# A change to a kernel

A Trainium2 kernel in raw Bass. Each change is traced through the code before it is run; then its result is given, and at the end why.

## The inputs

The reference program's inputs, by name, type and shape:

~~~text
x: float32 [1, 128, 256]
ctx_768: float32 [1, 12544, 192]
L0_xattn_Wq: float32 [256, 256]
L0_xattn_bq: float32 [256]
L0_xattn_Wk: float32 [192, 256]
L0_xattn_bk: float32 [256]
L0_xattn_Wv: float32 [192, 256]
L0_xattn_bv: float32 [256]
L0_xattn_W1: float32 [256, 512]
L0_xattn_b1: float32 [512]
L0_xattn_W2: float32 [512, 256]
L0_xattn_b2: float32 [256]
L0_attn_c_attn_w: float32 [256, 768]
L0_attn_c_attn_b: float32 [768]
L0_attn_c_proj_w: float32 [256, 256]
L0_attn_c_proj_b: float32 [256]
L0_ffn_Wg: float32 [256, 8]
L0_ffn_bg: float32 [8]
L0_ffn_W1: float32 [8, 256, 1024]
L0_ffn_b1: float32 [8, 1024]
L0_ffn_W2: float32 [8, 1024, 256]
L0_ffn_b2: float32 [8, 256]
L1_xattn_Wq: float32 [256, 1024]
L1_xattn_Wk: float32 [192, 1024]
L1_xattn_Wv: float32 [192, 1024]
L1_xattn_Wo: float32 [1024, 256]
L1_xattn_bo: float32 [256]
L1_attn_W: float32 [256, 256]
L1_ffn_router_kernel_DE: float32 [256, 8]
L1_ffn_kernel_gating_EDF: float32 [8, 256, 512]
L1_ffn_kernel_up_EDF: float32 [8, 256, 512]
L1_ffn_kernel_down_EFD: float32 [8, 512, 256]
~~~

## The kernel

This version passes the check below. Parts that the changes do not touch are left out, as marked.

~~~python
from contextlib import ExitStack
import numpy as np
import concourse.bass as bass
from concourse import mybir
F32 = mybir.dt.float32
F16 = mybir.dt.float16
ALU = mybir.AluOpType
ACT = mybir.ActivationFunctionType
AX = mybir.AxisListType
P = 128
EPS = 1e-5
H = 16
VS = 32.0
EXP_SHIFT = 8 * 0.6931471805599453
VS16 = float(np.array([VS, VS], np.float16).view(np.float32)[0])
class Settle:
    def __init__(self, engine, sem):
        self.engine, self.sem, self.n = engine, sem, 0
# ... lines 19 to 22 left out
def bc(ap, axis, shape):
    return ap.unsqueeze(axis).to_broadcast(shape)
def by_rows(region, a, n):
    return region[:, 0:a * n].rearrange("p (a n) -> p a n", a=a)
def perceiver_kernel(nc, d, out):
# ... lines 28 to 34 left out
    CH = 7
    NCH = NT // CH
    assert NT % CH == 0
    CW = CH * C
    MAXC = 448
    MAXB = 2
    CLEN = CH * P
    assert CLEN == MAXB * MAXC
    CB = C - P
    NF, NF1 = F0 // P, F1 // P
    with ExitStack() as ctx:
        def sb(name, shape, dt):
            return ctx.enter_context(nc.sbuf_tensor(name, shape, dt))
        def sem(name):
            return ctx.enter_context(nc.semaphore(name))
# ... lines 50 to 53 left out
        q_max, q_one, q_two = (q_all[:, n, :] for n in range(3))
# ... lines 55 to 58 left out
        stage = sb("stage", [P, 4 * CW], F32)
# ... lines 60 to 65 left out
        wv16 = sb("wv16", [P, 4, 1024], F16)
        v16 = sb("v16", [P, 2 * 8 * 130], F16)
        cp = wv16[:, 0:2, :].rearrange("p a n -> p (a n)").bitcast(F32).rearrange("p (k n) -> p k n", k=4)
        W = sb("W", [P, 15680], F32)
        ctx32 = [W[:, 1536 + n * CW:1536 + (n + 1) * CW] for n in range(3)]
        x = sb("x_tok", [P, D], F32)
        xn = sb("xn", [P, D], F32)
        xnT = sb("xnT", [P, 2, P], F32)
        att = sb("att", [P, 1024], F32)
        ident = sb("ident", [P, P], F32)
        ident16 = sb("ident16", [P, P], F16)
# ... lines 77 to 82 stand in the diff
        minus_half = sb("minus_half", [P, 1], F32)
# ... lines 84 to 93 stand in the diff
        ld_ctx = [sem(f"ld_ctx{n}") for n in range(3)]
        ld_cp = sem("ld_cp")
        ld_keys = [sem(f"ld_keys{n}") for n in range(2)]
# ... lines 97 to 102 stand in the diff
        COLS_IN, TAIL_IN, GATE_IN = 6 * 16, 13 * 16, 15 * 16
        EARLY = 40
        PROJ_IN = (16, 4 * 16)
# ... lines 106 to 109 left out
        constants, rows_blank, keys_const = sem("constants"), sem("rows_blank"), sem("keys_const")
# ... lines 111 to 117 left out
        q_projected, q_read, q_hi, q_low, q_placed = (
            sem(n) for n in ("q_projected", "q_read", "q_hi", "q_low", "q_placed"))
        wk_scaled, wk_made, wv_made = sem("wk_scaled"), sem("wk_made"), sem("wv_made")
        max_scored, max_reduced, max_copied, max_merged, maxima_made, shift_made, shift_turned, rows_made = (
            sem(n) for n in ("max_scored", "max_reduced", "max_copied", "max_merged", "maxima_made", "shift_made",
                             "shift_turned", "rows_made"))
        late_scored, late_reduced = sem("late_scored"), sem("late_reduced")
# ... lines 125 to 154 left out
        def row_select(name):
            return ident[0:8, BR[name]:BR[name] + 1].to_broadcast([8, P])
        class XA:
            pass
        L0, L1 = XA(), XA()
        L0.n, L0.dh, L0.hp, L0.inner = 0, 16, 8, 256
        L0.wq, L0.wk, L0.wv = W[:, 0:512], W[:, 512:1024], W[:, 1024:1536]
        L0.wk16 = wv16[:, :, 256:512]
        L0.wv_low = wv16[:, 3, 0:256], wv16[:, 3, 512:768]
        L0.running = W[:, 5568:7360].bitcast(F16).rearrange("p (h k) -> p h k", h=H // 4)
# ... lines 165 to 171 stand in the diff
        L1.wv_low = wv16[:, 3, :], q_max[:, 0:1024]
        L1.wk16 = spare.rearrange("p (a n) -> p a n", a=4)
        L1.running = W[:, 8960:14336].bitcast(F16).rearrange("p (h k) -> p h k", h=H // 2)
        L1.k_parts = ([p16_flat[:, n * CLEN:(n + 1) * CLEN] for n in range(4)]
                      + [W[:, 14784 + 448 * n:14784 + 448 * (n + 1)].bitcast(F16) for n in range(2)])
        L1.copied = [r.bitcast(F16) for r in (att[:, 0:672], W[:, 7168:7840], W[:, 7840:8512])]
        L1.dram = dram("keys1_hi", (1024, M)), dram("keys1_low", (1024, M))
        L1.apart, L1.shift_rows = 1, slice(64, 96)
        L0.merge_after, L1.merge_after = 2, 1
        def low_after(L, b):
            return 3 if L is L0 and b % 2 and b < L0.nB - 1 else 2
        for L in (L0, L1):
            L.nI = L.inner // P
            L.nB = NCH * L.nI
        L0.k0, L1.k0 = 0, L0.nB
        L0.ng, L1.ng = 1, 2
        for L in (L0, L1):
# ... lines 189 to 193 left out
        L0.gw, L1.gw = 256, 512
# ... lines 195 to 200 left out
        def wview(off, a, b):
            return W[:, off:off + a * b].rearrange("p (a b) -> p a b", a=a)
        def v_tile(n):
            w = 8 * L1.vw
# ... lines 205 to 211 stand in the diff
        shift_hi, shift_pair = small[:, 176:184].bitcast(F16), small[:, 144:176]
        ORDER0 = "pair ab keys1 pair lo values pair values values pair keys0 values".split()
        def heads_of(L, u):
            h = u // (L.hp // 2) * L.hp + u % (L.hp // 2)
            return h, h + L.apart
        def turns_of0():
            turns = [("ab", 0, 0), ("lo", 0, 0), ("keys", 0, 0)]
            for c in range(NCH):
                h = u = 0
                for kind in ORDER0:
                    if kind == "pair":
# ... lines 223 to 242 left out
        TURNS = (turns_of0(), turns_of1())
        def banks_of0():
            places, before, last, n_one = [], [], {}, 0
            for i, (kind, n, h) in enumerate(TURNS[0]):
                if kind == "max":
                    own = (4, 5) if is_direct(L0, h) else (2, 3)
                elif kind == "keys":
                    own = 0, 1
                elif kind == "ab":
                    own, n_one = (6, 7), 0
                else:
                    own, n_one = (6 + n_one % 2,), n_one + 1
# ... lines 255 to 274 left out
        for L in (L0, L1):
# ... lines 276 to 293 left out
        def part_stores(L, c, g=0):
            last = L.k0 + L.place[c, (g + 1) * (L.nI // L.ng) - 1]
            return [16 * ((last - n) // 3 + 1) for n in range(3)]
        def turn_left(L, i, bank):
            kind, n, h = TURNS[L.n][i]
# ... lines 299 to 310 left out
        KW0_HOMES = stage[:, 0:3584], W[:, 1536:5120]
        KW0 = [r[:, 1792 * k:1792 * (k + 1)].bitcast(F16).rearrange("p (s k) -> p s k", s=4)
               for r in KW0_HOMES for k in range(2)]
        p_whole = [r[:, 1024 * k:1024 * (k + 1)] for r in (p16_flat.bitcast(F32), W[:, 5568:7616]) for k in range(2)]
        VW0, G0 = L0.dh + 1, H // 2
        VT0 = G0 * VW0
        VROW = CH * VT0 + 16
        VPARTS = ((0, 2), (2, 4), (4, 5), (5, CH))
        v_out = spare[:, 0:4 * VROW].bitcast(F32).rearrange("p (g n) -> p g n", g=2)
        v_in = [W[:, 11840 + n * VROW:11840 + (n + 1) * VROW] for n in range(3)]
        values_dram = dram("values0", (NCH, P, 2, VROW), F32)
        O0_BANK, T0_BANK = 6, 7
        PAIRS0 = NT // 2
        assert NT % 2 == 0
        late_keys = [W[:, CLEN // 2 * n:CLEN // 2 * (n + 1)].bitcast(F16) for n in range(3)]
# ... lines 326 to 332 stand in the diff
            g, c = n // NCH, n % NCH
            return g * PAIRS0 + -(-(c + 1) * CH // 2)
        LATE_PLACES = 3
        def late_upto(p, place):
# ... lines 337 to 342 stand in the diff
               for n in range(2)]
        O1_BANK = 5
        def s_bank(i):
# ... lines 346 to 419 left out
        def sync(sp):
            def load_blocks(s, region, src):
                a, n = src.shape[0] // P, src.shape[1]
                sp.dma_start(by_rows(region, a, n), src.rearrange("(a p) n -> p a n", p=P)).then_inc(s, 16)
            def load_split(s, region, src):
                n = src.shape[1]
                sp.dma_start(region[:, 0:n], src[0:P, :]).then_inc(s, 16)
                sp.dma_start(region[0:CB, n:2 * n], src[P:C, :]).then_inc(s, 16)
# ... lines 428 to 433 left out
            def store_keys(L, b):
                c, i = L.blocks[b]
                n = L.k0 + b
                rows, ks = slice(i * P, (i + 1) * P), slice(c * CLEN, (c + 1) * CLEN)
                sp.wait_ge(keys_hi, n + 1)
                sp.dma_start(L.dram[0][rows, ks], k_part(L, b, 0)).then_inc(st_hi[n % 3], 16)
                sp.wait_ge(keys_low, n + 1)
                sp.dma_start(L.dram[1][rows, ks], k_part(L, b, 1)).then_inc(st_low[n % 3], 16)
            def wait_stores(L, c, g=0):
                for n, value in enumerate(part_stores(L, c, g)):
                    sp.wait_ge(st_hi[n], value)
                    sp.wait_ge(st_low[n], value)
            def load_keys0(n):
                g, c = n // NCH, n % NCH
# ... lines 448 to 456 stand in the diff
                    sp.wait_ge(late_scored, LATE_PER_CHUNK * (c - 2))
                sp.dma_start(late_keys[c % 3], L0.dram[0][P:2 * P, c * CLEN:(c + 1) * CLEN]).then_inc(ld_late[c % 3], 16)
            def store_values(c):
                for u, own in enumerate((slice(0, 4 * VT0), slice(4 * VT0, VROW))):
                    sp.wait_ge(values0_out, 4 * c + 2 * u + 2)
                    sp.dma_start(values_dram[c, :, :, own], v_out[:, :, own]).then_inc(st_val[u], 16)
            def load_values0(n):
# ... lines 464 to 468 left out
                sp.dma_start(v_in[n % 3], values_dram[c, :, g, :]).then_inc(ld_val[n % 3], 16)
            def load_keys1(n):
# ... lines 471 to 476 left out
                both, hi = KW1[n % 2]
                ks, rows = slice(c * CLEN, (c + 1) * CLEN), slice(g * 512, (g + 1) * 512)
                hi_rows = hi[0:64, :, :]
                for dst, part in ((both[0:64, :, :], 0), (both[64:P, :, :], 1), (hi_rows, 0)):
                    src = L1.dram[part][rows, ks].rearrange("(h p) k -> p h k", p=64)
                    if n == 1 and dst is hi_rows:
                        sp.wait_ge(maxima_made, 4)
                    sp.dma_start(dst, src).then_inc(ld_keys[n % 2], 16)
# ... lines 485 to 500 left out
            for c in range(NCH):
                for i in range(L0.nI):
                    store_keys(L0, c * L0.nI + i)
                if c + 4 < NCH:
                    load_chunk(c + 4)
# ... lines 506 to 514 stand in the diff
                    if c == 7:
                        sp.wait_ge(q_projected, 2)
                        sp.wait_ge(wv_made, 1)
# ... lines 518 to 564 left out
            for b in range(L1.nB):
                store_keys(L1, b)
                if 0 <= b - EARLY < 24:
                    if b == EARLY:
                        wait_stores(L1, 0)
                    h, part = (b - EARLY) // 3, (b - EARLY) % 3
                    both, hi = KW1[0]
                    dst = (both[0:64, h, :], both[64:P, h, :], hi[0:64, h, :])[part]
                    sp.dma_start(dst, L1.dram[part % 2][h * 64:(h + 1) * 64, 0:CLEN]).then_inc(ld_keys[0], 16)
# ... lines 574 to 592 left out
        def gpsimd(pool):
# ... lines 594 to 627 left out
            pool.memset(wv16[0:CB, 3, 512:768].bitcast(F32), 0.0).then_inc(rows_blank, 1)
            pool.wait_ge(rows_blank, 1)
# ... lines 630 to 635 left out
            pool.tensor_scalar(bk_scaled, cols[:, bk:bk + 2], VS, None, ALU.mult).then_inc(bk_made, 1)
            pool.wait_ge(bk_made, 1)
            pool.wait_ge(ld_wv, WV_IN[0])
            settle(split_weights16(L0.wv, wv16[:, :, 0:256], 256, L0.wv_low[1][CB:P, :]))
            settle(pool.memset(v_out[:, :, :], 0.0))
            for g in range(2):
# ... lines 642 to 663 stand in the diff
                pool.wait_ge(ctx_hi_cast, c + 1)
                pool.wait_ge(ctx_split, c)
                for t in range(CH):
                    ins = pool.tensor_tensor(ctx16[c % 4][:, t, C:2 * C], whole[:, t, :], ctx16[c % 4][:, t, 0:C],
                                             ALU.subtract)
                ins.then_inc(ctx_split, 1)
            pool.wait_ge(ctx_split, NCH)
# ... lines 671 to 678 stand in the diff
            pool.wait_ge(step_pe, PE_B2)
            pool.memset(q_two[CB:P, :].bitcast(F32), 0.0).then_inc(rows_blank, 1)
            pool.wait_ge(rows_blank, 2)
            pool.wait_ge(exp_summed, NE)
            pool.memset(q_max.bitcast(F32), 0.0).then_inc(rows_blank, 1)
            pool.wait_ge(rows_blank, 3)
            rsqrt_var(3)
            pool.wait_ge(wk_made, 2)
            pool.memset(KW1[0][1][CB:P, :, :].rearrange("p h k -> p (h k)").bitcast(F32), VS16).then_inc(keys_const, 1)
            pool.wait_ge(keys_const, 2)
            pool.wait_ge(q_hi, 4)
            hi, both = (t.rearrange("p (i j q) -> p i j q", i=8, j=2) for t in (q_max, q_one))
            for j in range(2):
                rows = slice(64 * j, 64 * (j + 1))
                settle(pool.tensor_copy(both[0:CB, :, j, :], hi[rows, :, j, :]))
                ins = pool.tensor_copy(both[CB:P, :, j, :], hi[rows, :, j, :])
# ... lines 695 to 701 stand in the diff
            for n in range(2):
                pool.memset(v_tile(n)[:, :, L1.dh:L1.dh + 1], 1.0)
                ins = pool.memset(v_tile(n)[:, :, L1.dh + 1:L1.dh + 2], 0.0)
            ins.then_inc(wv_made, 1)
            pool.wait_ge(wv_made, 2)
            pool.wait_ge(max_scored, n_max(L1, NCH - 1, H // 2 - 1))
            settle(pool.memset(q_max[0:CB, 0:1024].bitcast(F32), 0.0))
            pool.tensor_copy(q_max[CB:P, 0:1024], wv16[0:CB, 3, :]).then_inc(low_placed, 1)
            pool.wait_ge(low_placed, 1)
            pool.wait_ge(maxima_made, 4)
            pool.memset(KW1[1][1][CB:P, :, :].rearrange("p h k -> p (h k)").bitcast(F32), VS16).then_inc(keys_const, 1)
            pool.wait_ge(keys_const, 3)
            for e in range(SPLIT):
                pool.wait_ge(ld_exp1[e], 48)
                for n in range(3):
# ... lines 717 to 719 left out
                    pool.tensor_tensor(low, raw, hi, ALU.subtract).then_inc(w1_split, 1)
# ... lines 721 to 723 left out
        def tensor(pe):
            def mm(out_, lhsT, rhs, start, stop, **kw):
                return pe.matmul(out_, lhsT, rhs, start=start, stop=stop, **kw)
# ... lines 727 to 729 left out
            def turn_xn(k, bank):
                pe.wait_ge(ln_xn, k + 1)
                pe.transpose(ps[:, bank, 0:P], xn[:, 0:P], ident[:, :])
                pe.transpose(ps[:, bank, P:2 * P], xn[:, P:2 * P], ident[:, :]).then_inc(ln_turned, 1)
# ... lines 734 to 743 left out
            def turn_ab(c, bank, hi_left):
                c16 = ctx16[c % 4]
                hi, b = (ps[:, bank + n, :].bitcast(F16) for n in range(2))
# ... lines 747 to 763 left out
            def project_keys(L, b, bank):
# ... lines 765 to 779 left out
                for n, (k0, k1) in enumerate(banks):
                    rows = slice(n * CB, (n + 1) * CB)
# ... lines 782 to 799 left out
            def score_four(c, u, banks):
                n, e = u // 2, u % 2
                pe.wait_ge(keys_hi, 2 * c + 1)
                for r in range(4):
                    rows, h = slice(32 * r, 32 * (r + 1)), 2 * r + e
                    ins = mm(ps[:, banks[r // 2] + r % 2, 0:MAXC], q_max[rows, h * P:(h + 1) * P],
                             k_part(L0, 2 * c, 0)[rows, n * MAXC:(n + 1) * MAXC], True, True)
                    if r % 2:
                        ins.then_inc(max_scored, 1)
            def score_pair(L, c, h, banks):
                b = L.place[c, h // L.hp]
                pe.wait_ge(keys_hi, L.k0 + b + 1)
                for n in range(MAXB):
                    for j in range(2):
                        rows, hj = slice(64 * j, 64 * (j + 1)), h + j * L.apart
                        ins = mm(ps[:, banks[j] + n, 0:MAXC], q_max[rows, hj * P:(hj + 1) * P],
# ... lines 816 to 821 stand in the diff
                    hi_left = []
                    for turn, own in BEFORE[L.n][i]:
                        for left in turn_left(L, turn, own):
                            if kind == "ab" and own == bank:
                                hi_left.append(left)
# ... lines 827 to 833 stand in the diff
                        turn_lo(n, bank)
                    elif kind == "keys":
                        if L is L0 and n == 0:
                            pe.wait_ge(ld_bias, COLS_IN)
                            pe.transpose(ps[:, 3, 0:P], col_in, ident[:, :]).then_inc(cols_turned, 1)
                        project_keys(L, n, bank)
                    elif kind == "values":
                        values0(n, h, bank)
                    elif is_direct(L, h):
                        if n == 0:
                            pe.wait_ge(q_hi, 1 if L is L0 else 4)
                        if L is L1 and i == len(TURNS[1]) - 1:
                            pe.wait_ge(shift_made, 3)
                            pe.wait_ge(keys_low, L.k0 + L.nB - 1)
                            mm(ps[L.shift_rows, 0, 0:P], shift_pair, ident[:, :], True, True).then_inc(shift_turned, 1)
                        if L is L0:
                            score_four(n, h - L.apart, BANK[0][i - 1:i + 1])
                        else:
                            score_pair(L, n, h - L.apart, BANK[1][i - 1:i + 1])
                if L is L0:
                    pe.wait_ge(keys_low, L0.nB)
# ... lines 855 to 861 stand in the diff
                if g and t == 0:
                    pe.wait_ge(late_reduced, len(LATE))
# ... lines 864 to 874 stand in the diff
                pe.wait_ge(exped, i + 1)
                if t % CH == 0:
                    pe.wait_ge(ld_val[n % 3], 16 * (n // 3 + 1))
                for k in range(2):
                    for r in range(4):
# ... lines 880 to 886 stand in the diff
            def score_late(j):
                c, h, half = LATE[j]
                if j >= 3:
# ... lines 890 to 901 stand in the diff
                        while done < late_upto(p, place):
                            score_late(done)
                            done += 1
                        if place == 0 and p == 0:
                            run_on(0, 5)
# ... lines 907 to 914 stand in the diff
                            score0(p // PAIRS0, p % PAIRS0 * 2 + place)
                    if p:
                        weigh0((p - 1) // PAIRS0, (p - 1) % PAIRS0 * 2)
                        weigh0((p - 1) // PAIRS0, (p - 1) % PAIRS0 * 2 + 1)
                pe.wait_ge(outT_made, 1)
                for k in range(4):
                    ins = pe.transpose(ps[:, T0_BANK, k * P:(k + 1) * P], att[:, 512 + k * P:512 + (k + 1) * P],
                                       ident[:, :])
                ins.then_inc(outT_turned, 1)
            def score1(g, t, j):
# ... lines 925 to 927 left out
                if t % CH == 0 and j == 0:
                    pe.wait_ge(ld_keys[n % 2], 48 * (n // 2 + 1) + 21 * 16 * (1 - n % 2))
                    if n == 1:
                        pe.wait_ge(keys_const, 3)
                own = slice(t % CH * P, (t % CH + 1) * P)
                both, hi = KW1[n % 2]
# ... lines 934 to 959 left out
            def attend1():
                first_pass(L1)
                pe.wait_ge(wv_made, 2)
                pe.wait_ge(keys_const, 2)
                pe.wait_ge(keys_low, L1.k0 + L1.nB)
                for i in range(2 * NT + 1):
                    g, t = i // NT, i % NT
                    if i < 2 * NT:
# ... lines 968 to 970 left out
                            pe.wait_ge(values_made, i - 1)
                        if i == FIRST:
# ... lines 973 to 979 stand in the diff
                        for j in range(2):
                            score1(g, t, j)
                    else:
                        pe.wait_ge(att_made, 2)
                        for k in range(4):
                            ins = pe.transpose(ps[:, 3, k * P:(k + 1) * P], att[:, k * P:(k + 1) * P], ident[:, :])
                        ins.then_inc(wo_turned, 1)
                    if i == SECOND_SHIFT:
                        pe.wait_ge(shift_made, 4)
                        pe.wait_ge(low_made, 2 * i)
                        mm(ps[L1.shift_rows, (2 * i - 1) % 3, 0:P], shift_pair, ident[:, :], True,
                           True).then_inc(shift_turned, 1)
# ... lines 992 to 1036 left out
            for a in range(2):
                for j in range(2):
                    for r in range(4):
                        rows, n = slice(32 * r, 32 * (r + 1)), 2 * a + j
# ... lines 1041 to 1045 left out
            def quarter(r):
# ... lines 1047 to 1050 left out
                for i in range(4):
                    v0 = 16 * sa_head(r, i)
# ... lines 1053 to 1187 left out
            def down1(p):
# ... lines 1189 to 1193 left out
                for f in range(NF1):
                    if e < SPLIT:
                        hi, low = (t[:, f, :] for t in fuse_parts[b])
# ... lines 1197 to 1208 left out
        def scalar(act):
# ... lines 1210 to 1220 left out
            def keys_out(L, b, bank):
                n = L.k0 + b
                src, dst = ps_row[:, 512 * bank:512 * bank + CLEN], k_part(L, b, 0)
# ... lines 1224 to 1235 left out
            def copy_maxima(L, c, h, bank):
                banks = 2 if L is L0 else 3
                src = ps[:, bank:bank + banks, 0:MAXC]
                act.wait_ge(max_scored, n_max(L, c, h if L is L0 else h + 1))
                if m := N_MRG.get((L.n, c, h)):
                    if m > 3:
                        act.wait_ge(max_merged, m - 3)
                    dst = L.copied[m % 3]
                else:
                    dst = L.running[:, among(L, h), :]
                act.copy(dst.rearrange("p (n k) -> p n k", n=banks), src).then_inc(max_copied, 1)
            def values0_copy(c, u, bank):
                a, b = VPARTS[u]
                src = ps[:, bank, :].rearrange("p (g h c) -> p g h c", g=2, c=L0.dh)
                dst = v_out[:, :, a * VT0:b * VT0].rearrange("p g (h c) -> p g h c", c=VW0)
# ... lines 1251 to 1330 left out
            for r in range(4):
                act.wait_ge(sa_centred, r + 1)
                own = sa_prob[:, 4 * r:4 * (r + 1), :]
# ... lines 1334 to 1377 left out
            for j in range(2):
                rows = slice(64 * j, 64 * (j + 1))
# ... lines 1380 to 1402 left out
        def vector(dve):
# ... lines 1404 to 1408 left out
            def tt(out_, a, b, op):
                return dve.tensor_tensor(out_, a, b, op)
# ... lines 1411 to 1426 left out
            def keys_low_out(L, b, bank):
                n = L.k0 + b
                src = ps_row[:, 512 * bank:512 * bank + CLEN]
                hi, low = (k_part(L, b, part) for part in range(2))
# ... lines 1431 to 1440 left out
            def merge(L, c, h):
# ... lines 1442 to 1445 left out
                own = L.running[:, among(L, h), :]
                tt(own, own, L.copied[m % 3], ALU.max).then_inc(max_merged, 1)
            def first_pass(L):
                turns, first_maxima = TURNS[L.n], maxima1(0)
                for i in range(len(turns) + 3):
                    kind, n, h = turns[i] if i < len(turns) else ("end", 0, 0)
                    if kind == "ab":
                        dve.wait_ge(b_turned, n + 1)
                        dve.tensor_copy(ctxT_b[:, n * CLEN:(n + 1) * CLEN],
                                        ps[:, BANK0[i] + 1, :].bitcast(F16)[:, 0:CLEN]).then_inc(b_out, 1)
                        if 0 < n < POOL_SPLITS - 1:
                            split_chunk(n + 1)
                    elif kind == "lo":
                        dve.wait_ge(lo_turned, n + 1)
                        dve.tensor_copy(ctxT_a_lo[:, n * CLEN:(n + 1) * CLEN],
                                        ps[:, BANK0[i], :].bitcast(F16)[:, 0:CLEN]).then_inc(lo_out, 1)
# ... lines 1462 to 1480 left out
                    if 0 <= i - L.merge_after < len(turns):
                        kind, n, h = turns[i - L.merge_after]
# ... lines 1483 to 1486 left out
                if L is L0:
# ... lines 1488 to 1491 left out
                    heads = L.running[:, 0:2, :].rearrange("p e (r k) -> p e r k", r=2)
                    for _ in range(3):
                        w //= 2
                        settle(tt(heads[:, :, :, 0:w], heads[:, :, :, 0:w], heads[:, :, :, w:2 * w], ALU.max))
                    dve.tensor_reduce(mx_all[:, 4:8], mpart0, AX.X, ALU.max)
                    dve.tensor_reduce(mx_all[:, 0:4].rearrange("p (r e) -> p e r", r=2), heads[:, :, :, 0:w], AX.X,
# ... lines 1498 to 1500 left out
                    place_shift0(0, O0_BANK)
            def shift0(g):
                own = slice(G0 * g, G0 * (g + 1))
# ... lines 1504 to 1518 stand in the diff
                    k = 2 * c + half
                    dve.tensor_reduce(late_parts[:, h - G0, k:k + 1], ps[:, LATE_BANKS[j % 3], 0:MAXC], AX.X,
                                      ALU.max).then_inc(late_reduced, 1)
                dve.wait_ge(late_reduced, len(LATE))
                dve.tensor_reduce(mx_all[:, G0:H], late_parts, AX.X, ALU.max).then_inc(maxima_made, 1)
                dve.wait_ge(maxima_made, 2)
                shift0(1)
                place_shift0(1, T0_BANK)
            def maxima1(g):
                pairs, own = slice(4 * g, 4 * (g + 1)), slice(8 * g, 8 * (g + 1))
                last, mx, hi16 = small[:, 376 + 4 * g:380 + 4 * g], mx_all[:, own], shift_hi[:, own]
# ... lines 1530 to 1535 left out
                heads = running.rearrange("p u (n k) -> p u n k", n=3)[:, :, 0:3:2, :]
# ... lines 1537 to 1552 left out
                tt(shift_pair[:, H + 8 * g:H + 8 * (g + 1)], mx, hi16, ALU.subtract).then_inc(shift_made, 1)
            def add_shifts(g, bank):
                rows, heads = L1.shift_rows, slice(8 * g, 8 * (g + 1))
                dve.wait_ge(shift_turned, 3 + g)
                dve.wait_ge(rows_blank, 3)
                tt(q_two[rows, g * 1024:(g + 1) * 1024].rearrange("p (h q) -> p h q", h=8),
                   bc(ps[rows, bank, 0:P], 1, [32, 8, P]), bc(by16[rows, heads], 2, [32, 8, P]),
                   ALU.mult).then_inc(rows_made, 1)
            def read_q0():
                dve.wait_ge(q_projected, 2)
                dve.wait_ge(cols_made, 1)
                for g in range(2):
                    ts(qT[:, g, :], ps[:, 5, g * P:(g + 1) * P], col("L0_xattn_bq", g), 0.25, ALU.add,
                       ALU.mult).then_inc(q_read, 1)
            def place_q0(g):
# ... lines 1568 to 1570 left out
                tt(q_max[:, g * 1024:(g + 1) * 1024].rearrange("p (h q) -> p h q", h=8),
                   bc(q_part[:, g, :], 1, [P, 8, P]), bc(head16[:, :], 2, [P, 8, P]), ALU.mult).then_inc(q_hi, 1)
            def split_values1(i):
# ... lines 1574 to 1582 left out
                tt(v4[:, :, L1.dh + 2:L1.vw], vp, v4[:, :, 0:L1.dh], ALU.subtract).then_inc(values_made, 1)
            def normalise0():
                dve.wait_ge(weighed, NT)
                dve.tensor_copy(att[:, 512:1024], ps[:, O0_BANK, :]).then_inc(outT_made, 1)
# ... lines 1587 to 1591 left out
                tt(att[:, 0:D].rearrange("p (h c) -> p h c", h=H), o[:, :, 0:L0.dh], bc(inv, 2, [P, H, L0.dh]),
                   ALU.mult).then_inc(att_made, 1)
# ... lines 1594 to 1611 left out
            def divide1():
# ... lines 1613 to 1616 left out
                for b in range(3):
# ... lines 1618 to 1620 left out
                    tt(att[:, h0 * dh:(h0 + nh) * dh].rearrange("p (h c) -> p h c", h=nh), o[:, :, dh + 2:vw],
                       o[:, :, 0:dh], ALU.add).then_inc(sums_added, 1)
# ... lines 1623 to 1626 left out
                tt(a, a, bc(inv, 2, [P, 8, L1.dh]), ALU.mult).then_inc(att_made, 1)
# ... lines 1628 to 1637 left out
            def attend1():
                first_pass(L1)
                second_maxima, first_sums = maxima1(1), divide1()
                for g in range(2):
                    for t in range(NT):
# ... lines 1643 to 1646 left out
                        for j in range(2):
                            dve.wait_ge(exped, n_scored1(g, t, j))
                            tt(p_split(1, t % 2, j), s_bank(2 * i + j), p_split(0, t % 2, j),
                               ALU.subtract).then_inc(low_made, 1)
# ... lines 1651 to 1656 left out
            def gate(k, bank, second):
# ... lines 1658 to 1663 left out
                ts(g_pr, logits, mxe, None, ALU.subtract).then_inc(gate_pr, 1)
# ... lines 1665 to 1675 left out
                if second:
                    settle(dve.tensor_reduce(mxe, g_pr, AX.X, ALU.max))
                    ts(g_pr, g_pr, mxe, None, ALU.subtract).then_inc(gate_pr, 1)
# ... lines 1679 to 1686 left out
                ts(g_w, g_w, tot, None, ALU.mult).then_inc(gate_made, 1)
                dve.wait_ge(gate_made, k + 1)
            def add_expert(p, first):
# ... lines 1690 to 1692 left out
                dve.scalar_tensor_tensor(out=x[:, :], in0=ps[:, 6 + b, 0:D], scalar=g[:, e:e + 1], in1=x[:, :],
                                         op0=ALU.mult, op1=ALU.add).then_inc(exp_added, 1)
                dve.wait_ge(exp_added, first + p + 1)
            dve.memset(col_in, 0.0).then_inc(col_blank, 1)
            dve.memset(shift_pair, 0.0)
# ... lines 1698 to 1703 stand in the diff
            split_chunk(1)
            attend0()
            dve.wait_ge(step_pe, PE_AT)
            ts(sa_attT[:, 0, :], ps[:, 0, 0:P], col("L0_xattn_bv", 0), None, ALU.add)
            ts(sa_attT[:, 1, :], ps[:, 0, P:2 * P], col("L0_xattn_bv", 1), None, ALU.add).then_inc(step_dve, 1)
            dve.wait_ge(step_pe, PE_HID)
            for f in range(4):
                ins = ts(ff_hT[:, f, :], ps[:, 1, f * P:(f + 1) * P], col("L0_xattn_b1", f), 0.0, ALU.add, ALU.max)
# ... lines 1712 to 1721 left out
            mx = small[:, 16:32]
            dve.wait_ge(step_pe, PE_SC)
            for r in range(4):
                scores = ps[:, 4 + r, :].rearrange("p (n q) -> p n q", n=4)
                own = mx[:, 4 * r:4 * (r + 1)]
                settle(dve.tensor_reduce(own, scores, AX.X, ALU.max))
                tt(sa_prob[:, 4 * r:4 * (r + 1), :], scores, bc(own, 2, [P, 4, P]), ALU.subtract).then_inc(sa_centred, 1)
            for r in range(4):
                own = slice(r * P, (r + 1) * P)
# ... lines 1731 to 1733 left out
                tt(sa_out[:, own], ps[:, r, 0:P], per_sum[:, own], ALU.mult).then_inc(sa_scaled, 1)
            def split_w2(e):
                hi, low = w2_parts[e % 2]
                dve.wait_ge(w2_cast, e + 1)
                dve.scalar_tensor_tensor(out=low, in0=by_rows(EXPERT0[e][1], NF, D), scalar=WS, in1=hi, op0=ALU.mult,
                                         op1=ALU.subtract).then_inc(w2_split, 1)
            def split_hidden(e, k):
                own = slice(4 * k, 4 * (k + 1))
                hi, low = (t[:, own, :] for t in h_parts[e % 2])
# ... lines 1743 to 1746 left out
                tt(low, hT2[e % 2][:, own, :], hi, ALU.subtract).then_inc(h_split, 1)
# ... lines 1748 to 1772 left out
            dve.wait_ge(q_hi, 4)
            hi, low = (t.rearrange("p (b i j q) -> p b i j q", b=2, i=4, j=2) for t in (q_max, q_two))
            q4 = ps[:, 6:8, :].rearrange("p b (i q) -> p b i q", i=4)
            for j in range(2):
                rows = slice(64 * j, 64 * (j + 1))
# ... lines 1778 to 1812 left out
            for p in range(NE):
# ... lines 1814 to 1819 left out
                if e < SPLIT:
                    hi, low = fuse_parts[b]
# ... lines 1822 to 1835 left out
_OUTS = [((1, 128, 256), "float32")]
def kernel(**inputs):
# ... lines 1838 to 1847 left out
    shape, dtype = _OUTS[0]
# ... lines 1849 to 1852 left out
~~~

## The check

Each version is built for the chip and then run in the instruction-level simulator with its race detector on. The run must end, and the outputs must be finite and agree with the reference within bounds. A version can fail by a data race, a semaphore race, a deadlock, NaN or inf, wrong values, a read of memory that it has not written, or a refusal by the build. The simulator fills memory that was never written with NaN and refuses most reads of bytes that still belong to an earlier tile.

## Change 1, to the kernel above

~~~diff
--- before.py
+++ after.py
@@ -77,6 +77,7 @@
         causal = sb("causal", [P, P], F32)
         head16 = sb("head16", [P, 8], F32)
         by16 = sb("by16", [P, H], F32)
+        by8 = sb("by8", [P, 8], F32)
         lower = sb("lower", [P, NE, NE], F32)
         cols = sb("cols", [P, P], F32)
         small = sb("small", [P, 400], F32)
@@ -84,10 +85,10 @@
         ps = ctx.enter_context(nc.psum_tensor("ps", [P, 8, 512], F32))
         ps_row = ps[:, :, :].rearrange("p b n -> p (b n)")
         col_in = att[:, 0:P]
+        def dram(name, shape, dt=F16):
+            return nc.dram_tensor(name, shape, dt, kind="Internal").ap()
         bk_scaled = small[:, 234:236]
         quarter, ones32 = small[:, 48:50], small[:, 64:96]
-        def dram(name, shape, dt=F16):
-            return nc.dram_tensor(name, shape, dt, kind="Internal").ap()
         ld_x, ld_bias, ld_w, ld_w2, st_out = (sem(n) for n in ("ld_x", "ld_bias", "ld_w", "ld_w2", "st_out"))
         ld_exp0 = [sem(f"ld_exp0_{e}") for e in range(NE)]
         ld_exp1 = [sem(f"ld_exp1_{e}") for e in range(NE)]
@@ -97,6 +98,7 @@
         ld_group = [sem(f"ld_group{n}") for n in range(4)]
         ld_late = [sem(f"ld_late{n}") for n in range(3)]
         ld_wv, ld_wk0 = sem("ld_wv"), sem("ld_wk0")
+        st_q, ld_q = sem("st_q"), sem("ld_q")
         st_val, ld_val = ([sem(f"{name}{n}") for n in range(k)] for name, k in (("st_val", 2), ("ld_val", 3)))
         st_hi, st_low = ([sem(f"st_{part}{n}") for n in range(3)] for part in ("hi", "low"))
         POOL_SPLITS = 4
@@ -165,7 +167,7 @@
         L0.k_parts = [W[:, 9152 + 448 * n:9152 + 448 * (n + 1)].bitcast(F16) for n in range(6)]
         L0.copied = [p16_flat[:, n * CLEN:(n + 1) * CLEN] for n in range(3)]
         L0.dram = dram("keys0_hi", (256, M)), dram("keys0_low", (256, M))
-        L0.apart, L0.shift_rows = 4, slice(96, 128)
+        L0.apart, L0.shift_rows = 4, (slice(32, 64), slice(96, 128))
         L1.n, L1.dh, L1.hp, L1.inner = 1, 64, 2, 1024
         L1.wq, L1.wk = stage[:, 0:2048], stage[:, 2048:4096]
         L1.wv, L1.wo = stage[:, 0:2048], stage[:, 2048:4096]
@@ -205,7 +207,8 @@
             return v16[:, n % 2 * w:(n % 2 + 1) * w].rearrange("p (h c) -> p h c", h=8)
         qT = att[:, P:3 * P].rearrange("p (g q) -> p g q", g=2)
         q_part = att[:, 3 * P:4 * P].bitcast(F16).rearrange("p (g q) -> p g q", g=2)
-        q_rest = att[:, 4 * P:6 * P].rearrange("p (g q) -> p g q", g=2)
+        q_rest = att[:, 4 * P:5 * P].bitcast(F16).rearrange("p (g q) -> p g q", g=2)
+        q_dram = dram("q0_hi", (256, P)), dram("q0_low", (256, P))
         mpart = small[:, 256:256 + H // 2 * NCH].rearrange("p (h c) -> p h c", h=H // 2)
         mpart0 = small[:, 256:256 + H // 4 * 2 * NCH].rearrange("p (h k) -> p h k", h=H // 4)
         mx_all = small[:, 192:192 + H]
@@ -326,7 +329,7 @@
         late_parts = W[:, 5120:5120 + G0 * 2 * NCH].rearrange("p (h c) -> p h c", h=G0)
         LATE_BANKS = 4, 5, T0_BANK
         def late_units():
-            return [(c, G0 + h, k) for c in range(NCH) for h in range(G0) for k in range(2)]
+            return [(c, G0 + h + 4 * j, k) for c in range(NCH) for k in range(2) for h in range(4) for j in range(2)]
         LATE = late_units()
         LATE_PER_CHUNK = len(LATE) // NCH
         def weighed0(n):
@@ -337,6 +340,8 @@
             return min(-(-len(LATE) * (LATE_PLACES * p + place + 1) // (LATE_PLACES * (PAIRS0 - 2))), len(LATE))
         def bank0(g, t):
             return t % 2 * 2 if g == 0 else (t + 2) % 3 * 2
+        def p_place(h):
+            return h % 2 * 4 + h // 2
         def scored0(n):
             return n // NCH * NT + (n % NCH + 1) * CH
         KW1 = [[W[:, o:o + 3584].bitcast(F16).rearrange("p (h k) -> p h k", h=8) for o in (7168 * n, 7168 * n + 3584)]
@@ -448,9 +453,24 @@
                 wait_stores(L0, c)
                 if n >= 4:
                     sp.wait_ge(scored, scored0(n - 4))
-                for r, part in enumerate((0, 1, 0)):
-                    src = L0.dram[part][g * P:(g + 1) * P, c * CLEN:(c + 1) * CLEN].rearrange("(s p) k -> p s k", p=32)
-                    sp.dma_start(KW0[n % 4][32 * r:32 * (r + 1), :, :], src).then_inc(ld_group[n % 4], 16)
+                for part, off in ((0, 0), (1, 16), (0, 48)):
+                    src = L0.dram[part][g * P:(g + 1) * P, c * CLEN:(c + 1) * CLEN].rearrange(
+                        "(s j p) k -> j p s k", j=2, p=16)
+                    for j in range(2):
+                        r = 64 * j + off
+                        sp.dma_start(KW0[n % 4][r:r + 16, :, :], src[j]).then_inc(ld_group[n % 4], 16)
+            def store_q0():
+                sp.wait_ge(q_hi, 2)
+                for dst, part in zip(q_dram, (q_part, q_rest)):
+                    sp.dma_start(dst.rearrange("(g p) q -> p g q", p=P), part).then_inc(st_q, 16)
+            def load_q0():
+                sp.wait_ge(st_q, 32)
+                for part, off in ((0, 0), (0, 16), (1, 48)):
+                    src = q_dram[part].rearrange("(a j p) q -> j p a q", j=2, p=16)
+                    for j in range(2):
+                        r = 64 * j + off
+                        sp.dma_start(q_one[r:r + 16, 0:1024].rearrange("p (a q) -> p a q", a=8),
+                                     src[j]).then_inc(ld_q, 16)
             def load_late(c):
                 sp.wait_ge(st_hi[(2 * c + 1) % 3], 16 * ((2 * c + 1) // 3 + 1))
                 if c >= 3:
@@ -506,9 +526,14 @@
                 if c == NCH - 1:
                     sp.wait_ge(ctx_split, NCH)
                     sp.wait_ge(lo_turned, NCH)
+                    sp.wait_ge(keys_const, 1)
                     for n in range(4):
                         load_keys0(n)
                 store_values(c)
+                if c == 2:
+                    store_q0()
+                if c == 3:
+                    load_q0()
                 if c in (4, 5, 6):
                     load_values0(c - 4)
                 if c in (7, 8, 9):
@@ -642,22 +667,6 @@
                 ins = pool.memset(v_out[:, g, 0:CH * VT0].rearrange("p (h c) -> p h c", c=VW0)[:, :, L0.dh:VW0], 1.0)
             ins.then_inc(wv_made, 1)
             pool.wait_ge(wv_made, 1)
-            for g in range(2):
-                pool.wait_ge(q_hi, g + 1)
-                pool.tensor_tensor(q_two[:, g * 1024:(g + 1) * 1024].rearrange("p (h q) -> p h q", h=8),
-                                   bc(q_rest[:, g, :], 1, [P, 8, P]), bc(head16[:, :], 2, [P, 8, P]),
-                                   ALU.mult).then_inc(q_low, 1)
-                pool.wait_ge(q_low, g + 1)
-            hi, low, stack = (t.rearrange("p (g s n) -> p g s n", g=2, s=4) for t in (q_max, q_two, q_one))
-            for i in range(4):
-                rows = slice(32 * i, 32 * (i + 1))
-                settle(pool.tensor_copy(stack[0:32, :, i, :], hi[rows, :, i, :]))
-                settle(pool.tensor_copy(stack[32:64, :, i, :], hi[rows, :, i, :]))
-                ins = pool.tensor_copy(stack[64:96, :, i, :], low[rows, :, i, :])
-                if i < 3:
-                    settle(ins)
-            ins.then_inc(q_placed, 1)
-            pool.wait_ge(q_placed, 1)
             for c in range(POOL_SPLITS, NCH):
                 whole = ctx32[c % 3].rearrange("p (t c) -> p t c", t=CH)
                 pool.wait_ge(ld_ctx[c % 3], 16 * (c // 3 + 1))
@@ -671,8 +680,8 @@
             pool.wait_ge(lo_turned, NCH)
             pool.memset(bias_rows, 0.0).then_inc(tail_blank, 1)
             pool.wait_ge(tail_blank, 1)
-            settle(pool.memset(KW0_HOMES[0][96:P, :], VS16))
-            pool.memset(KW0_HOMES[1][96:P, :], VS16).then_inc(keys_const, 1)
+            settle(pool.memset(KW0_HOMES[0][32:P, :], VS16))
+            pool.memset(KW0_HOMES[1][32:P, :], VS16).then_inc(keys_const, 1)
             pool.wait_ge(keys_const, 1)
             rsqrt_var(1)
             rsqrt_var(2)
@@ -695,7 +704,7 @@
                 if j == 0:
                     settle(ins)
             ins.then_inc(q_placed, 1)
-            pool.wait_ge(q_placed, 2)
+            pool.wait_ge(q_placed, 1)
             pool.wait_ge(ld_wv, WV_IN[1])
             settle(pool.memset(wv16[CB:P, 3, :].bitcast(F32), 0.0))
             settle(split_weights16(L1.wv, wv16[:, :, 0:1024], 1024))
@@ -816,6 +825,10 @@
                                  k_part(L, b, 0)[rows, n * MAXC:(n + 1) * MAXC], True, True)
                         if n == MAXB - 1:
                             ins.then_inc(max_scored, 1)
+            def turn_shift0(bank):
+                for rows in L0.shift_rows:
+                    ins = mm(ps[rows, bank, 0:P], shift_pair, ident[:, :], True, True)
+                ins.then_inc(shift_turned, 1)
             def first_pass(L):
                 for i, (kind, n, h) in enumerate(TURNS[L.n]):
                     bank = BANK[L.n][i]
@@ -827,7 +840,7 @@
                             else:
                                 pe.wait_ge(*left)
                     if L is L1 and bank == 6 and not BEFORE[L.n][i]:
-                        pe.wait_ge(q_low, 4)
+                        pe.wait_ge(q_low, 2)
                     if kind == "ab":
                         turn_ab(n, bank, hi_left)
                     elif kind == "lo":
@@ -855,7 +868,7 @@
                     run_on(1, 20)
                     pe.wait_ge(shift_made, 1)
                     pe.wait_ge(values0_out, 4 * NCH)
-                    mm(ps[L.shift_rows, O0_BANK, 0:P], shift_pair, ident[:, :], True, True).then_inc(shift_turned, 1)
+                    turn_shift0(O0_BANK)
             def score0(g, t):
                 i, n = g * NT + t, g * NCH + t // CH
                 bank = bank0(g, t)
@@ -864,11 +877,13 @@
                 elif i >= 2:
                     pe.wait_ge(exped, i - 2 if g else i - 1)
                 if t % CH == 0:
-                    pe.wait_ge(ld_group[n % 4], 48 * (n // 4 + 1))
+                    pe.wait_ge(ld_group[n % 4], 96 * (n // 4 + 1))
                 own = slice(t % CH * P, (t % CH + 1) * P)
                 for s in range(4):
-                    ins = mm(ps[:, bank + s // 2, s % 2 * 256:(s % 2 + 1) * 256], KW0[n % 4][:, s, own],
-                             q_one[:, (4 * g + s) * 256:(4 * g + s + 1) * 256], True, True)
+                    for j in range(2):
+                        rows = slice(64 * j, 64 * (j + 1))
+                        ins = mm(ps[:, bank + j, s * P:(s + 1) * P], KW0[n % 4][rows, s, own],
+                                 q_one[rows, (4 * g + s) * P:(4 * g + s + 1) * P], True, True)
                 ins.then_inc(scored, 1)
             def weigh0(g, t):
                 i, n = g * NT + t, g * NCH + t // CH
@@ -880,7 +895,7 @@
                         h = 4 * k + r
                         v0 = t % CH * VT0 + h * VW0
                         ins = mm(ps[32 * r:32 * (r + 1), O0_BANK, (2 * g + k) * P:(2 * g + k + 1) * P],
-                                 v_in[n % 3][:, v0:v0 + 32], p_whole[i % 4][:, h * P:(h + 1) * P],
+                                 v_in[n % 3][:, v0:v0 + 32], p_whole[i % 4][:, p_place(h) * P:(p_place(h) + 1) * P],
                                  i == 0 and k == 0, t == NT - 1, skip_group_check=True)
                 if t % 2:
                     ins.then_inc(weighed, 1)
@@ -890,12 +905,14 @@
                     pe.wait_ge(late_reduced, j - 2)
                 if j % LATE_PER_CHUNK == 0:
                     pe.wait_ge(ld_late[c % 3], 16 * (c // 3 + 1))
-                mm(ps[:, LATE_BANKS[j % 3], 0:MAXC], q_max[:, h * P:(h + 1) * P],
-                   late_keys[c % 3][:, half * MAXC:(half + 1) * MAXC], True, True).then_inc(late_scored, 1)
+                k = (h - G0) // 4
+                rows = slice(64 * k, 64 * (k + 1))
+                mm(ps[:, LATE_BANKS[j % 3], 0:MAXC], q_max[rows, h * P:(h + 1) * P],
+                   late_keys[c % 3][rows, half * MAXC:(half + 1) * MAXC], True, True).then_inc(late_scored, 1)
             def attend0():
                 first_pass(L0)
                 pe.wait_ge(keys_const, 1)
-                pe.wait_ge(q_placed, 1)
+                pe.wait_ge(ld_q, 96)
                 done = 0
                 for p in range(2 * PAIRS0 + 1):
                     for place in range(LATE_PLACES):
@@ -907,8 +924,7 @@
                             pe.wait_ge(rows_made, 1)
                         elif place == 0 and p == PAIRS0 - 1:
                             pe.wait_ge(shift_made, 2)
-                            mm(ps[L0.shift_rows, T0_BANK, 0:P], shift_pair, ident[:, :], True,
-                               True).then_inc(shift_turned, 1)
+                            turn_shift0(T0_BANK)
                         elif place == 0 and p == PAIRS0:
                             pe.wait_ge(rows_made, 2)
                         if place < 2 and p < 2 * PAIRS0:
@@ -973,7 +989,7 @@
                             pe.wait_ge(low_placed, 1)
                         value_products(v_bank(i), t, L1.wv_low, slice(g * L1.gw, (g + 1) * L1.gw)).then_inc(values_summed, 1)
                         if i == 0:
-                            pe.wait_ge(q_placed, 2)
+                            pe.wait_ge(q_placed, 1)
                             pe.wait_ge(rows_made, 3)
                         if i == SECOND_SHIFT + 1:
                             pe.wait_ge(rows_made, 4)
@@ -1504,15 +1520,15 @@
                 mx, hi16 = mx_all[:, own], shift_hi[:, own]
                 settle(ts(mx, mx, -1.0 / VS, EXP_SHIFT, ALU.mult, ALU.add))
                 settle(dve.tensor_copy(hi16, mx))
-                dve.tensor_copy(shift_pair[:, own], hi16)
-                tt(shift_pair[:, H + G0 * g:H + G0 * (g + 1)], mx, hi16, ALU.subtract).then_inc(shift_made, 1)
+                dve.tensor_copy(shift_pair[:, 0:G0], hi16)
+                tt(shift_pair[:, G0:2 * G0], mx, hi16, ALU.subtract).then_inc(shift_made, 1)
             def place_shift0(g, bank):
-                rows, heads = L0.shift_rows, slice(G0 * g, G0 * (g + 1))
                 dve.wait_ge(shift_turned, g + 1)
-                dve.wait_ge(rows_blank, 1)
-                tt(q_one[rows, g * 1024:(g + 1) * 1024].rearrange("p (h q) -> p h q", h=8),
-                   bc(ps[rows, bank, 0:P], 1, [32, 8, P]), bc(by16[rows, heads], 2, [32, 8, P]),
-                   ALU.mult).then_inc(rows_made, 1)
+                for j, turned in enumerate(L0.shift_rows):
+                    rows = slice(turned.start, turned.start + 16)
+                    ins = tt(q_one[rows, g * 512:(g + 1) * 512].rearrange("p (s q) -> p s q", s=4),
+                             bc(ps[rows, bank, 0:P], 1, [16, 4, P]), bc(by8[rows, j:8:2], 2, [16, 4, P]), ALU.mult)
+                ins.then_inc(rows_made, 1)
             def late_maxima():
                 for j, (c, h, half) in enumerate(LATE):
                     dve.wait_ge(late_scored, j + 1)
@@ -1698,6 +1714,7 @@
             dve.wait_ge(constants, 1)
             dve.tensor_copy(ident16[:, :], ident[:, :]).then_inc(ident16_made, 1)
             dve.tensor_reduce(by16[:, :], ident[:, :].rearrange("p (a h) -> p h a", h=H), AX.X, ALU.add)
+            dve.tensor_reduce(by8[:, :], ident[:, :].rearrange("p (a h) -> p h a", h=8), AX.X, ALU.add)
             dve.wait_ge(ld_x, 16)
             layernorm(0)
             split_chunk(0)
~~~

### Trace

**Step 1. The hunks in order.**
- `by8 = sb("by8", [P, 8], F32)` adds 32 bytes per partition.
- `dram` is defined earlier. `st_q` and `ld_q` are new semaphores.
- `L0.shift_rows` becomes a pair, 32:64 and 96:128.
- `q_rest` becomes F16 in `att[:, 512:640]`. `q_dram` is a new pair of DRAM tensors.
- `late_units` is reordered, and `p_place` is new.
- `load_keys0` makes six 16-row DMAs. `store_q0` and `load_q0` are new, and SP waits on `keys_const`.
- Pool loses the `q_two` products and the `q_one` copies. Its `VS16` memsets grow to rows 32:P.
- `q_placed` waits drop from 2 to 1, and the `q_low` wait drops from 4 to 2.
- `turn_shift0`, `score0`, `weigh0` and `score_late` change on PE.
- `shift0`, `place_shift0` and the `by8` reduction change on DVE.

**Step 2. Do key rows and query rows pair up?** In `load_keys0`, group row 32s + 16j + p goes to `KW0` row 64j + off + p, slot s, which is local head 2s + j. The offsets are hi at 0, low at 16 and hi at 48. In `load_q0`, head 2a + j goes to `q_one` row 64j + off, column block a. The offsets there are hi at 0, hi at 16 and low at 48. The products are hi·hi, low·hi and hi·low, as before. With a = 4g + s, `score0` reads `(4g+s)*P`: g=0, s=0 reads columns 0:128, and g=1, s=3 reads 896:1024. Indices agree.

**Step 3. Is every contracted row written?** For j=0 the rows are 0–15, 16–31 and 48–63 by DMA, and 32–47 by the memset in `KW0` and by `place_shift0` in `q_one`. For j=1 they are 64–79, 80–95 and 112–127 by DMA, and 96–111 likewise. `place_shift0` covers columns 0:512 and then 512:1024. No NaN row remains.

**Step 4. Does the wider memset race with the key loads?** `KW0_HOMES[0][32:P]` now overlaps DMA rows 48–95 and 112–127. SP runs `sp.wait_ge(keys_const, 1)` before the first four loads. The first memset is settled and the second carries the increment, so both have landed. Later loads touch only the six DMA row ranges, so the constants survive. The old contents of these homes are released to Pool by `ctx_split` NCH and `lo_turned` NCH, the two waits that SP also uses. Pool needs neither key load to reach the memset, so no cycle forms there.

**Step 5. Is that memset legal?** It starts at partition 32 and spans 96 partitions on Pool, in SBUF. Every compute access printed from partition 32, other than the two `VS16` memsets, spans at most 32. The Trainium skill does not say whether a Pool write may span quadrants from a start of 32. This remains an open risk of a refusal, not an established fault.

**Step 6. Query round trip.** `store_q0` waits for `q_hi` 2. The increment sits on the `q_max` product, and Pool formerly read `q_rest` behind that same semaphore. The lines that write `q_rest` are left out. Two stores bring `st_q` to 32, and `load_q0` waits for exactly 32. The Trainium skill's DMA page requires the full completion count before a dependent DMA, and this wait gives it. Six loads give 96, which is PE's `ld_q` wait. Source and destination are both F16. `normalise0` rewrites `att[:, 512:1024]` only after `weighed`, hence after `ld_q`.

**Step 7. Can SP block at c=2?** SP has already issued chunk loads up to 6. In the old code Pool waited for `q_hi` 2 before splitting chunk 4, so `q_hi` 2 did not need later chunk splits. PE does not need `ld_q` until `first_pass(L0)` ends. No cycle is visible.

**Step 8. Removed increments.** `q_low` loses two and the L1 wait falls from 4 to 2. `q_placed` loses one, and Pool and PE both wait for 1. The remaining `q_low` increments are in left-out lines. The L0 readers of `q_placed` moved to `ld_q`. The removed `rows_blank` 1 wait covered a memset of `wv16`, which `place_shift0` does not touch.

**Step 9. Shifts.** `shift_pair[:, 0:8]` holds hi and `[:, 8:16]` holds low. Transposed, row 32 + r holds column r. `by8[p, h]` is 1 where p % 8 = h. For j=1, s=2 the rows 96+5 and 96+13 survive, which are hi and low of head 5, and that head belongs at block 4g + 2. This is right. `shift0(1)` overwrites the columns only after `shift_turned` 1 was awaited in `place_shift0(0)`. `turn_shift0` increments on its second matmul, and matmuls complete in order. L1's stale columns meet zeros of `by16`, or are rewritten.

**Step 10. PSUM in `score0`.** j=0 uses array rows 0–63 and j=1 uses 64–127. The PSUM page warns that two row tiles must not write one bank at a time. The outputs are `bank + j`, so the tiles keep apart: i=0 uses banks 0 and 1, i=1 uses 2 and 3. The four blocks per bank are single matmuls, and a start flag clears bits, not data. Reuse waits on `exped`. N = 128, so s=3 ends at column 512.

**Step 11. Head order after exp.** Head 5 lies in bank 1, block 2, hence place 6. `p_place(5)` = 1*4 + 2 = 6. Head 0 gives 0 and head 7 gives 7. The values still use `h * VW0`.

**Step 12. Late scores.** For chunk 0 the units are heads 8, 12, 9, 13 and on, half 0 first. Head 12 gives k=1 and rows 64:128, and its own rows are 64–79. The zeros of `q_max` dropped in the other half add nothing. Banks go 4, 5, 7, and unit 3 waits for `late_reduced` 1 before bank 4, so its other row tile meets no live write. Each chunk still has 16 units. `late_parts` is indexed by head and half, so the order is free.

**Step 13. Semaphore totals.** `ld_group` gets 6·16 = 96 per load. Load n+4 is issued only after `scored0(n)`, whose scores waited for the earlier 96. Counts cannot mix.

**Step 14. Weighing.** The layout, counts and bank separation all close. The riskiest new access is the DMA overwrite of memset rows in `KW0`, closed by `sp.wait_ge(keys_const, 1)`. The 96-partition memset from partition 32 is the main doubt, with the left-out `q_low` lines after it. The forecast is a pass, with a build refusal as the likeliest alternative.

Verdict before the run: it passes the check (chance of passing: 64 in 100).

### Result

The version was refused by the build.

~~~text
AssertionError: Memset output 0 (stage) accesses 96 partitions starting at partition 32; an SBUF/PSUM operand of a non-DMA instruction must start at partition 0 (up to 128 partitions), 64 (up to 64) or 32 or 96 (up to 32)
  line 1867, in kernel: perceiver_kernel(nc, args, out)
  line 1849, in perceiver_kernel: block.gpsimd(gpsimd)
  line 683, in gpsimd: settle(pool.memset(KW0_HOMES[0][32:P, :], VS16))
~~~

## Trying a fix

Step 5 named this risk: `KW0_HOMES[0][32:P, :]` is the 96-partition operand on `stage`, where a start at 32 allows 32. The `KW0_HOMES[1]` line repeats the slip. Both memsets need legal quadrants covering rows 32–47 and 96–111; `L0.shift_rows` supplies them.

~~~diff
--- before.py
+++ after.py
@@ -681,6 +681,9 @@
             pool.memset(bias_rows, 0.0).then_inc(tail_blank, 1)
             pool.wait_ge(tail_blank, 1)
-            settle(pool.memset(KW0_HOMES[0][32:P, :], VS16))
-            pool.memset(KW0_HOMES[1][32:P, :], VS16).then_inc(keys_const, 1)
+            const_lo, const_hi = L0.shift_rows
+            settle(pool.memset(KW0_HOMES[0][const_lo, :], VS16))
+            settle(pool.memset(KW0_HOMES[0][const_hi, :], VS16))
+            settle(pool.memset(KW0_HOMES[1][const_lo, :], VS16))
+            pool.memset(KW0_HOMES[1][const_hi, :], VS16).then_inc(keys_const, 1)
             pool.wait_ge(keys_const, 1)
             rsqrt_var(1)
~~~

Each memset now starts at 32 or 96 and spans 32 partitions. Rows 64–95 need no constant, because the DMAs write them all. Three settled memsets precede the one that increments `keys_const`, so its count stays 1 and the key loads follow every memset. The refusal hid everything after it: the left-out `q_low` lines and the new query round trip remain unproved. A pass is more likely than not. Chance of passing: 77 in 100.

The patched version passed the check.

The run confirms that the split memsets cure the refusal, and that nothing which it had hidden fails the check; the patched version was not run on a chip. Each home's memset becomes two, with two more settles on Pool. Change 1 stays whole: only the constants in rows 64–95 go, and the key loads overwrite those. The forecast's doubt about `q_low` waits concerned left-out lines; no run tested that hunk alone.

## Why change 1 failed

The build accepts a compute operand by its start partition and span together, and the message itself states the rule. Before the change, the slice `96:P` kept these lines legal: it starts a quadrant and ends with it. Moving only the start broke that.

The build refuses this version, so no program exists and nothing reaches a chip.

The trace in hindsight. Step 5 went wrong in how it ended. It took the right line, counted the span and saw that no printed compute access from that start, other than the two `VS16` memsets, is as wide. It then left the point as "an open risk", and the last step forecast a pass.

The missing fact is the start and span rule, which the message gives. The printed code agrees with it but does not prove it: the old memsets used `96:P`, the removed copies wrote `stack[0:32]`, `stack[32:64]` and `stack[64:96]` one by one, and `for rows in L0.shift_rows:` keeps rows 32–63 and 96–127 as separate operands. The rule, set against `32:P`, decides the case before the run.

Step 4 holds: its overlap question concerns ordering, and the patched version keeps the wait on `keys_const` that answers it.

To carry over. When a change sets the start partition or the span of an SBUF or PSUM operand of a non-DMA instruction, check each start with its span: by the message, 0 allows up to 128 partitions, 64 up to 64, and 32 or 96 up to 32. A slice such as `32:P` is refused though `96:P` was accepted.
